# A change to a kernel

A Trainium2 kernel in raw Bass. Each change is traced through the code before it is run; then its result is given, and at the end why.

## The inputs

From the reference program:

~~~python
kernel_name = 'mk_hybrid_d2_jaxref_r4_899c4c'
~~~

The reference program's inputs, by name, type and shape:

~~~text
L0_attn_a_x: float32 [1, 2048, 512]
L0_attn_a_W_in: float32 [512, 512]
L0_attn_a_b_in: float32 [512]
L0_attn_a_W_gx: float32 [8, 64, 32]
L0_attn_a_b_gx: float32 [8, 32]
L0_attn_a_W_ga: float32 [8, 64, 32]
L0_attn_a_b_ga: float32 [8, 32]
L0_attn_a_a_real: float32 [256]
L0_attn_a_a_imag: float32 [256]
L0_attn_a_W_out: float32 [512, 512]
L0_attn_a_b_out: float32 [512]
L0_attn_b_Wdt: float32 [512, 512]
L0_attn_b_bdt: float32 [512]
L0_attn_b_Wb: float32 [512, 512]
L0_attn_b_bb: float32 [512]
L0_attn_b_Wc: float32 [512, 512]
L0_attn_b_bc: float32 [512]
L0_attn_b_a_raw: float32 [512, 16]
L0_attn_b_B_base: float32 [512, 16]
L0_attn_b_C_base: float32 [512, 16]
L0_attn_b_D: float32 [512]
L0_ffn_weight: float32 [512, 512]
L0_ffn_bias: float32 [512]
L1_attn_a_Wq: float32 [512, 512]
L1_attn_a_bq: float32 [512]
L1_attn_a_Wk: float32 [512, 512]
L1_attn_a_bk: float32 [512]
L1_attn_a_Wv: float32 [512, 512]
L1_attn_a_bv: float32 [512]
L1_attn_a_Wo: float32 [512, 512]
L1_attn_a_bo: float32 [512]
L1_attn_a_spiral_weight: float32 [16]
L1_attn_a_helix_rotation: float32 [512]
L1_attn_b_qkv_w: float32 [6144, 512]
L1_attn_b_out_w: float32 [512, 2048]
L1_attn_b_gate_w: float32 [2048, 512]
L1_attn_b_norm_w: float32 [2048]
L1_ffn_router_weight: float32 [64, 512]
L1_ffn_gate_up_proj: float32 [64, 512, 384]
L1_ffn_down_proj: float32 [64, 192, 512]
~~~

## The kernel

This version passes the check below. Parts that the changes do not touch are left out, as marked.

~~~python
import math
from contextlib import ExitStack
import concourse.bass as bass
import concourse.mybir as mybir
F32 = mybir.dt.float32
BF16 = mybir.dt.bfloat16
I32 = mybir.dt.int32
U32 = mybir.dt.uint32
ALU = mybir.AluOpType
ACT = mybir.ActivationFunctionType
AX = mybir.AxisListType
P = 128
T = 2048
D = 512
TT = T // P
DT = D // P
NB = 512
TC = T // NB
# ... lines 19 to 27 left out
class Layer:
# ... lines 29 to 39 left out
    def sb(self, name, shape, dt=F32):
        return self.ctx.enter_context(self.nc.sbuf_tensor(f"{self.name}_{name}", shape, dt))
    def ps(self, name, shape, dt=F32):
        return self.ctx.enter_context(self.nc.psum_tensor(f"{self.name}_{name}", shape, dt))
    def sem(self, name):
        self.sems.append(self.nc.alloc_semaphore(f"{self.name}_{name}"))
# ... lines 46 to 48 left out
def setup(nc, g):
    with Layer(nc, "setup") as L:
        nothing = L.sb("nothing", [P, D + E_N])
# ... lines 52 to 54 left out
        def _(sp):
            sp.wait_ge(blank, 1)
            for s in range(SPARE // P):
                rows = slice(T + s * P, T + (s + 1) * P)
                sp.dma_start(g.z_dram[rows, :], nothing[:, :]).then_inc(cleared, 16)
                for x in range(2):
                    sp.dma_start(g.y_dram[x][rows, :], nothing[:, 0:D]).then_inc(cleared, 16)
# ... lines 62 to 90 left out
def normalized_features(nc, g, name, zt, weights=()):
    with Layer(nc, name) as L:
# ... lines 93 to 104 left out
        def _(dve):
# ... lines 106 to 111 left out
            with dve.Fori(0, TT // 2 - 1) as pair:
                for b in range(2):
                    dve.wait_ge(zt_done, pair * 2 + (b + 1))
                    normalize(pair * 2 + (2 + b), b)
        @block.tensor
        def _(pe):
# ... lines 118 to 126 left out
            with pe.Fori(0, TT // 2 - 1) as pair:
                for b in range(2):
                    transposes(pair * 2 + (2 + b), b, False)
        @block.scalar
        def _(act):
            norm.on_scalar(act)
            with act.Fori(0, TT // 2) as pair:
                for b in range(2):
                    act.wait_ge(zt_done, pair * 2 + b + 1)
                    nc.scalar.copy(zt[:, :, bass.ds((pair * 2 + b) * P, P)], zt_ps[:, b, :, :]).then_inc(zt_ready, 1)
# ... lines 137 to 175 left out
def lru(nc, g):
    TH = T // 2
    HT = TT // 2
    with Layer(nc, "lru") as L:
# ... lines 180 to 327 left out
        def _(act):
            A = nc.scalar
            link = Chain(act, act_chain)
            def root_of_variance(p):
                act.wait_ge(have_var, p + 1)
                A.activation(dev[:, 4 * p:4 * p + 4], dev[:, 4 * p:4 * p + 4], ACT.Sqrt).then_inc(have_dev, 1)
            def features(p):
                for i in range(4 * p, 4 * p + 4):
# ... lines 336 to 339 left out
                    A.copy(z[:, p % 2, :, i % 4 * P:(i % 4 + 1) * P], zy_ps[:, n % 2, :].rearrange("p (k c) -> p k c", c=P)).then_inc(zt_ready, 1)
            def weight_features():
                for k in range(DT):
                    act.wait_ge(zt_done, W_AT + k + 1)
                    A.copy(g.ffn_wt[:, k, :], zy_ps[:, (W_AT + k) % 2, :]).then_inc(zt_ready, 1)
            def inputs_out(b, fs):
                for f in fs:
                    n = DT * b + f
                    act.wait_ge(x_done, n + 1)
                    A.activation(xh[:, f, b * NB:(b + 1) * NB], x_ps[:, n % 2, :], ACT.Identity, bias=b_in[:, f:f + 1]).then_inc(x_out, 1)
            def gates_out(b):
                for n in range(4):
                    act.wait_ge(g_done, 4 * b + n + 1)
                    A.activation(gates[:, n // 2, n % 2, b * NB:(b + 1) * NB], g_ps[:, n, :], ACT.Sigmoid,
                                 bias=b_g[:, n // 2, n % 2:n % 2 + 1]).then_inc(g_out, 1)
            def sizes(t, r):
                cols = slice(t * TH, (t + 1) * TH)
                act.wait_ge(dve_step, after_vector(t, f"th{r}"))
                link(A.activation(size[r], gates[:, 1, r, cols], ACT.Exp, scale=fall[:, r:r + 1]))
                link(A.activation(gates[:, 1, r, cols], gates[:, 1, r, cols], ACT.Exp, scale=fall2[:, r:r + 1]))
                act.sem_inc(act_step, 1)
            def own_turn(t, r):
                act.wait_ge(dve_step, after_vector(t, f"own{r}"))
                link(A.activation(cos_own[r], sin_own[r], ACT.Abs))
                link(A.activation(sin_own[r], sin_own[r], ACT.Sin))
                link(A.activation(cos_own[r], cos_own[r], ACT.Sin, scale=-1.0, bias=half_pi[:, 0:1]))
                act.sem_inc(act_step, 1)
            def sum_turn(t, r):
                act.wait_ge(dve_step, after_vector(t, f"sum{r}"))
                link(A.activation(cos_sum[r], sin_sum[r], ACT.Abs))
                link(A.activation(sin_sum[r], sin_sum[r], ACT.Sin))
                link(A.activation(cos_sum[r], cos_sum[r], ACT.Sin, scale=-1.0, bias=half_pi[:, 0:1]))
                act.sem_inc(act_step, 1)
            def squares(t, r):
                link(A.activation(th[r], sin_own[r], ACT.Square))
                act.sem_inc(act_step, 1)
            def parts(t, r):
                cols = slice(t * TH, (t + 1) * TH)
                act.wait_ge(dve_step, after_vector(t, f"mix{r}"))
                link(A.activation(sin_own[r], th[r], ACT.Square, bias=1.0))
                link(A.activation(gates[:, 1, r, cols], cos_own[r], ACT.Square))
                link(A.activation(th[r], th[r], ACT.Identity, bias=1.0))
                act.sem_inc(act_step, 1)
            def absolute(t, r):
                act.wait_ge(dve_step, after_vector(t, f"norm{r}"))
                link(A.activation(sin_own[r], sin_own[r], ACT.Sqrt))
                act.sem_inc(act_step, 1)
            def root(t, r):
                act.wait_ge(dve_step, after_vector(t, f"real{r}"))
                link(A.activation(th[r], sin_own[r], ACT.Ln, scale=0.5))
                link(A.activation(th[r], th[r], ACT.Exp, scale=-0.5))
                link(A.activation(sin_own[r], sin_own[r], ACT.Sqrt, scale=0.5))
# ... lines 392 to 402 left out
            link(A.activation(fall[:, :], a_real[:, :], ACT.Abs))
            link(A.activation(fall[:, :], fall[:, :], ACT.Exp, scale=-1.0))
            link(A.activation(fall[:, :], fall[:, :], ACT.Ln, bias=1.0))
# ... lines 406 to 443 left out
        def _(dve):
# ... lines 445 to 488 left out
            def angles(t, r):
# ... lines 490 to 494 left out
                for c in range(TH // NB):
                    cols = slice(c * NB, (c + 1) * NB)
# ... lines 497 to 507 left out
            def gate_and_unwind(t, r):
                cols = slice(t * TH, (t + 1) * TH)
# ... lines 510 to 531 left out
            def wind(t, r):
                cols = slice(t * TH, (t + 1) * TH)
# ... lines 534 to 536 left out
            def recur(t, r):
                cols = slice(t * TH, (t + 1) * TH)
# ... lines 539 to 606 left out
def ffn(nc, g, name):
    with Layer(nc, name) as L:
# ... lines 609 to 622 left out
        def _(dve):
# ... lines 624 to 631 left out
            with dve.Fori(0, TT // 2 - 1) as pair:
                for b in range(2):
                    i = pair * 2 + b
# ... lines 635 to 657 left out
        def _(pe):
# ... lines 659 to 672 left out
            with pe.Fori(0, TT // 2 - 1) as pair:
                for b in range(2):
                    product(pair * 2 + b, b)
                    transposes(pair * 2 + (2 + b), b)
# ... lines 677 to 679 left out
        def _(act):
            norm.on_scalar(act)
            with act.Fori(0, TT // 2) as pair:
                for b in range(2):
                    act.wait_ge(zt_done, pair * 2 + b + 1)
# ... lines 685 to 687 left out
def ssm(nc, g):
    with nc.sbuf_tensor("ssm_u", [P, DT, T], F32) as u:
        normalized_features(nc, g, "ssma", u)
        ssm_scan(nc, g, "ssmb", u)
def ssm_scan(nc, g, name, u):
    with Layer(nc, name) as L:
# ... lines 694 to 782 left out
        def _(act):
# ... lines 784 to 786 left out
            link(nc.scalar.activation(rate[:, :, :], rate[:, :, :], ACT.Exp, scale=-1.0))
# ... lines 788 to 791 left out
            def evacuate(e, tq):
                m = e * TC + tq
                cols = slice(tq * NB, (tq + 1) * NB)
# ... lines 795 to 806 left out
                nc.scalar.activation(soft[:, b, :], soft[:, b, :], ACT.Exp, scale=-1.0).then_inc(soft_step, 1)
# ... lines 808 to 813 left out
            def fade(e, n):
# ... lines 815 to 817 left out
                nc.scalar.activation(decay[:, s % RING, :], dt[:, e % 2, :], ACT.Exp, scale=rate[:, e, n:n + 1]).then_inc(decay_done, 1)
# ... lines 819 to 832 left out
        def _(dve):
# ... lines 834 to 841 left out
            def gain_in(e, tq):
                m = e * TC + tq
                cols = slice(tq * NB, (tq + 1) * NB)
# ... lines 845 to 849 left out
            def chunk(e, tq):
                m = e * TC + tq
                cols = slice(tq * NB, (tq + 1) * NB)
# ... lines 853 to 866 left out
            def outputs(e):
# ... lines 868 to 871 left out
                for t in range(TC):
                    cols = slice(t * NB, (t + 1) * NB)
# ... lines 874 to 903 left out
HEADS = 16
DH = D // HEADS
QH = P // DH
def attention(nc, g):
    with ExitStack() as ctx:
# ... lines 909 to 912 left out
        rows = ctx.enter_context(nc.sbuf_tensor("att_rows", [P, T], BF16))
        negp = ctx.enter_context(nc.sbuf_tensor("att_negp", [P, QH, P], BF16))
        with ExitStack() as inner:
            z = inner.enter_context(nc.sbuf_tensor("att_z", [P, DT, T], F32))
            wt = [inner.enter_context(nc.sbuf_tensor(f"att_wt{j}", [P, DT, D], F32)) for j in range(3)]
            normalized_features(nc, g, "atta", z, tuple(zip(("L1_attn_a_Wq", "L1_attn_a_Wk", "L1_attn_a_Wv", "L1_attn_a_Wo"), (*wt, wo))))
            attention_inputs(nc, g, "attb", z, wt, q, k, v, rows, negp)
        attention_heads(nc, g, "attc", q, k, v, rows, negp)
        project_and_add(nc, g, "atte", q, wo, g.dram["L1_attn_a_bo"])
def split_maxima(V, dve, neg, left_step, negp, peak, n, done):
    V.tensor_reduce(neg[:, :], peak.rearrange("p i h b -> p (i h) b"), axis=AX.X, op=ALU.max, negate=True).then_inc(left_step, 1)
    dve.wait_ge(left_step, 2 * n + 1)
    negs = neg[:, :].rearrange("p (i h) -> p i h", h=QH)
    parts = negp[:, :, :].rearrange("p i (h r) -> p i h r", r=DH)
# ... lines 927 to 929 left out
def attention_inputs(nc, g, name, z, wt, q, k, v, rows, negp):
    with Layer(nc, name) as L:
# ... lines 932 to 938 left out
        peak = L.sb("peak", [P, 2, QH, QH, TC])
        neg = L.sb("neg", [P, QH * QH])
        p_ps = L.ps("p_ps", [P, 2, NB])
        mx_ps = L.ps("mx_ps", [P, QH, NB])
        r_ps = L.ps("r_ps", [P, NB])
        r16 = r_ps[:, :].bitcast(BF16)[:, 0:NB].rearrange("p (i c) -> p i c", c=P)
        (loaded, chain, reduced, angles, consts, done, out, cleared, mx_done, mx_used, left_step, neg_done, rows_done, rows_ready) = (
            L.sem(s) for s in ("loaded", "chain", "reduced", "angles", "consts", "done", "out", "cleared", "mx_done", "mx_used",
# ... lines 947 to 956 left out
        UNITS = TT * TC
        HALVES = 2 * (len(blocks) - FIRST)
        units_after = [UNITS * (h + 1) // HALVES for h in range(HALVES)]
        @block.sync
        def _(sp):
# ... lines 962 to 967 left out
            for h in range(HEADS):
                r = (h % QH) * DH
                sp.dma_start(spiral[r:r + DH, h // QH:h // QH + 1],
                             g.dram["L1_attn_a_spiral_weight"][h:h + 1].partition_broadcast(DH)).then_inc(loaded, 16)
# ... lines 972 to 976 left out
        def _(pe):
# ... lines 978 to 993 left out
            def maxima(u):
                i, b = u // TC, u % TC
                for h in range(QH):
                    if u >= 1 and h % 2 == 0:
                        pe.wait_ge(mx_used, 2 * u - 1 + h // 2)
                    own = slice(h * DH, (h + 1) * DH)
                    ins = nc.tensor.matmul(mx_ps[:, h, :], q[own, 0, i * P:(i + 1) * P], k[own, 0, b * NB:(b + 1) * NB],
                                           start=True, stop=True)
                    if h % 2 == 1:
                        ins.then_inc(mx_done, 1)
            def turn_rows(tb):
# ... lines 1005 to 1007 left out
                for i in range(QH):
# ... lines 1009 to 1012 left out
            pe.wait_ge(out, FIRST)
            u = 0
            for h in range(HALVES):
                product(FIRST + h // 2, range(h % 2 * 2, h % 2 * 2 + 2))
                if units_after[h] > u:
                    maxima(u)
                    if u % 16 == 2 and u > 16:
                        turn_rows(u // 16 - 1)
                    u += 1
            turn_rows(TC - 1)
        @block.scalar
        def _(act):
            act.wait_ge(reduced, 1)
            nc.scalar.activation(scale[:, 1, :], rot[:, :], ACT.Sin).then_inc(angles, 1)
            nc.scalar.activation(tmp[:, :], rot[:, :], ACT.Abs).then_inc(angles, 1)
            act.wait_ge(angles, 2)
            nc.scalar.activation(scale[:, 0, :], tmp[:, :], ACT.Sin, scale=-1.0, bias=half_pi[:, 0:1]).then_inc(angles, 1)
            act.wait_ge(consts, 1)
            for n in range(QK_BLOCKS):
                j, f, t = blocks[n]
                act.wait_ge(done, n + 1)
                nc.scalar.activation(qk[j][:, f, t * NB:(t + 1) * NB], p_ps[:, n % 2, :], ACT.Identity, scale=scale[:, j, f:f + 1],
                                     bias=b_qk[:, j, f:f + 1]).then_inc(out, 1)
        @block.vector
        def _(dve):
            link = Chain(dve, chain)
            V = nc.vector
            dve.wait_ge(loaded, 16 * N_PAR)
            link(V.memset(half_pi[:, :], math.pi / 2))
            link(V.tensor_scalar(tmp[:, :], rot[:, :], 1.0 / TWO_PI, ROUND, ALU.mult, ALU.add))
            link(V.tensor_scalar(tmp[:, :], tmp[:, :], ROUND, -TWO_PI, ALU.subtract, ALU.mult))
            link(V.tensor_tensor(rot[:, :], rot[:, :], tmp[:, :], ALU.add))
            V.tensor_scalar(rot[:, :], rot[:, :], PI_BELOW, -PI_BELOW, ALU.min, ALU.max).then_inc(reduced, 1)
            dve.wait_ge(angles, 3)
            link(V.tensor_scalar(spiral[:, :], spiral[:, :], 1.0 / math.sqrt(DH), None, ALU.mult))
            link(V.tensor_tensor(scale[:, 0, :], scale[:, 0, :], spiral[:, :], ALU.mult))
            V.tensor_tensor(b_qk[:, :, :], b_qk[:, :, :], scale[:, :, :], ALU.mult).then_inc(consts, 1)
            dve.wait_ge(cleared, 1)
            def peaks(u):
                i, b = u // TC, u % TC
                tb = u // 16
                for hp in range(2):
                    dve.wait_ge(mx_done, 2 * u + hp + 1)
                    V.tensor_reduce(peak[:, tb % 2, i % QH, 2 * hp:2 * hp + 2, b], mx_ps[:, 2 * hp:2 * hp + 2, :],
                                    axis=AX.X, op=ALU.max).then_inc(mx_used, 1)
                if u % 16 == 15:
                    dve.wait_ge(mx_used, 2 * (u + 1))
                    if tb >= 1:
                        dve.wait_ge(rows_done, tb)
                    split_maxima(V, dve, neg, left_step, negp, peak[:, tb % 2], tb, neg_done)
            def value_tile(n):
                i = blocks[n][1]
                dve.wait_ge(done, n + 1)
                V.tensor_tensor(v[:, i, :], p_ps[:, n % 2, :], bv[:, :], ALU.add).then_inc(v_out, 1)
            def rows_out(tb):
                dve.wait_ge(rows_done, tb + 1)
                V.tensor_copy(rows[:, tb * NB:(tb + 1) * NB], r16.rearrange("p i c -> p (i c)")).then_inc(rows_ready, 1)
            u = 0
            for h in range(HALVES):
                if h % 2 == 1 and FIRST + h // 2 >= QK_BLOCKS:
                    value_tile(FIRST + h // 2)
                if units_after[h] > u:
                    peaks(u)
                    if u % 16 == 2 and u > 16:
                        rows_out(u // 16 - 1)
                    u += 1
            rows_out(TC - 1)
def attention_heads(nc, g, name, q, k, v, rows, negp):
    with Layer(nc, name) as L:
        LAG = 2
        UNITS = TT * TC
        ALL = DT * UNITS
        NP = 4
        SUMMED = (7, 8, 14, 15)
        POOLED = [i for i in range(TT) if i not in SUMMED]
        prob = L.sb("prob", [P, NP, QH, NB])
        acc = L.sb("acc", [P, 2, QH, NB])
        zsum = L.sb("zsum", [P, NB])
        tot = L.sb("tot", [P, NB])
# ... lines 1092 to 1098 stand in the diff
         sum_step) = (
            L.sem(s) for s in ("ones_ready", "s_done", "exp_done", "mx_done", "mx_used", "mx_step", "pv_done", "z_done", "pool_done",
                               "left_step", "neg_done", "o_out", "o_used", "sum_step"))
        vector_done = L.sem("vector_done")
        block = L.block()
        o_bank = ps[:, 7, :]
        def uses_of(U):
            f, w = U // UNITS, U % UNITS
            got = ["A", "B"] if f < DT - 1 else []
            if U >= LAG:
                done = (U - LAG) % TT
                if done == SUMMED[1]:
                    got.append("Z")
                if done == TT - 1:
                    got.append("F")
            if w % TT == 2 and ((f < DT - 1 and w > TT) or (f > 0 and w == 2)):
                got.append("R")
            return got
        use_at, n_use = {}, 0
        for U in range(ALL + LAG):
            for kind in uses_of(U):
                use_at[U, kind] = n_use
                n_use += 1
        LAST_GROUP = (DT - 1) * UNITS
        USES_BEFORE = min(n for (U, kind), n in use_at.items() if U >= LAST_GROUP)
        def use_banks(U, kind):
            if U >= LAST_GROUP:
                return 6
            return 3 + 2 * (use_at[U, kind] % 2)
        def rows_block(U):
            f, w = U // UNITS, U % UNITS
            return (f * TC + w // TT - 1) if w > TT else (f * TC - 1)
        def sums_after(U):
            n, i = U // TT, U % TT
            return 2 * n + (1 if i in SUMMED[:2] else 2)
        def summed_by(U):
            n, at = U // TT, POOLED.index(U % TT)
            if U < LAST_GROUP:
                return pool_done, n * len(POOLED) + at + 1
            return vector_done, (n - (DT - 1) * TC) * len(POOLED) + at + 1
        @block.gpsimd
        def _(pool):
            pool.memset(ones[:, :], 1.0).then_inc(ones_ready, 1)
            pool.memset(ones16[:, :], 1.0).then_inc(ones_ready, 1)
            for n in range((DT - 1) * TC):
                for at, i in enumerate(POOLED):
                    if at == 0:
                        continue
                    U = n * TT + i
                    pool.wait_ge(exp_done, (U + 1) * QH)
                    if at == 1 and n >= 2:
                        pool.wait_ge(z_done, 2 * (n - 1))
                    if at >= 2:
                        pool.wait_ge(pool_done, n * len(POOLED) + at)
                    before = prob[:, (U - 1) % NP, :, :] if at == 1 else acc[:, n % 2, :, :]
                    pool.tensor_tensor(acc[:, n % 2, :, :], before, prob[:, U % NP, :, :], ALU.add).then_inc(pool_done, 2 if at == 1 else 1)
        @block.tensor
        def _(pe):
            def take(U, kind):
                n = use_at[U, kind]
                if U >= LAST_GROUP:
                    pe.wait_ge(mx_used, n)
                elif n >= 2:
                    pe.wait_ge(mx_used, n - 1)
                return use_banks(U, kind)
            def score_bank(n):
                if n < QH * LAST_GROUP:
                    if n >= 3:
                        pe.wait_ge(exp_done, n - 2)
                    return n % 3
                at = n - QH * LAST_GROUP
                if at < 3:
                    pe.wait_ge(exp_done, n - 2)
                elif at < 6:
                    pe.wait_ge(mx_used, USES_BEFORE)
# ... lines 1174 to 1179 stand in the diff
                keys, cols = slice(i * P, (i + 1) * P), slice(t * NB, (t + 1) * NB)
                banks = []
                for h in heads:
                    banks.append(score_bank(QH * U + h))
                    own = slice(h * DH, (h + 1) * DH)
                    nc.tensor.matmul(ps[:, banks[-1], :], ones16[own, :], rows[own, cols], start=True, stop=False)
# ... lines 1186 to 1200 stand in the diff
                    pe.wait_ge(exp_done, (U + 1) * QH)
                    if i == 0 and U >= TT:
                        pe.wait_ge(o_out, U // TT)
                cols = slice(0, NB) if half is None else slice(half * NB // 2, (half + 1) * NB // 2)
                for h in range(QH):
                    at = (f * QH + h) * DH
                    last = nc.tensor.matmul(o_bank[h * DH:(h + 1) * DH, cols], v[:, i, at:at + DH], prob[:, U % NP, h, cols],
                                            start=(i == 0), stop=(i == TT - 1), skip_group_check=True)
                if half != 0:
                    last.then_inc(pv_done, 1)
            def sums(U, kind):
                n = U - LAG
                bank = take(U, kind)
                sources = [prob[:, (n - 1) % NP, :, :], prob[:, n % NP, :, :]]
                if kind == "F":
                    sem, count = summed_by(n - n % TT + POOLED[-1])
                    pe.wait_ge(sem, count)
                    sources.append(acc[:, n // TT % 2, :, :])
                for at, src in enumerate(sources):
                    for h in range(QH):
                        last = nc.tensor.matmul(ps[h * DH:(h + 1) * DH, bank, :], ones[:, :], src[:, h, :],
                                                start=(at == 0), stop=(at == len(sources) - 1), skip_group_check=True)
                last.then_inc(z_done, 1)
            def turn_rows(U):
                pe.wait_ge(neg_done, rows_block(U) + 1)
                bank = take(U, "R")
                to = ps[:, bank, :].bitcast(BF16)[:, 0:NB].rearrange("p (i c) -> p i c", c=P)
                for i in range(QH):
                    last = nc.tensor.transpose(to[:, i, :], negp[:, i, :], g.ident16[:, :])
                last.then_inc(mx_done, 1)
            pe.wait_ge(ones_ready, 2)
            for U in range(ALL + LAG):
                if UNITS <= U < ALL:
                    f, w = U // UNITS, U % UNITS
                    if w == 0:
                        pe.wait_ge(mx_step, f * TC - 1)
# ... lines 1237 to 1248 stand in the diff
                    if U < ALL:
                        scores(U, range(QH))
                    values(U - LAG, None)
                for kind in uses_of(U):
                    if kind in "ZF":
                        sums(U, kind)
                    elif kind == "R":
                        turn_rows(U)
        @block.scalar
        def _(act):
            def exponentials(U):
                if U >= NP:
                    act.wait_ge(pv_done, U - NP + 1)
                    if (U - NP) % TT in SUMMED:
                        act.wait_ge(z_done, sums_after(U - NP))
                    else:
                        sem, count = summed_by(U - NP)
                        act.wait_ge(sem, count)
                for h in range(QH):
# ... lines 1268 to 1274 stand in the diff
                    act.wait_ge(o_used, n - 1)
                nc.scalar.copy(o_raw[:, n % 2, :], o_bank).then_inc(o_out, 1)
            for U in range(ALL + LAG):
                if U < ALL:
                    exponentials(U)
                if U >= LAG and (U - LAG) % TT == TT - 1:
                    output((U - LAG) // TT)
# ... lines 1282 to 1294 stand in the diff
                n = f * TC + w // TT
                dve.wait_ge(mx_used, use_at[U, "B"] + 1)
                if n >= 1:
                    dve.wait_ge(mx_step, n)
                split_maxima(V, dve, neg, left_step, negp, peak[:, w // TT % 2], n, neg_done)
            def rows_out(U):
                tb = rows_block(U) % TC
                dve.wait_ge(mx_done, use_at[U, "R"] + 1 - z_before[U, "R"])
                source = ps[:, use_banks(U, "R"), :].bitcast(BF16)[:, 0:NB]
                V.tensor_copy(rows[:, tb * NB:(tb + 1) * NB], source).then_inc(mx_used, 1)
                dve.wait_ge(mx_used, use_at[U, "R"] + 1)
                dve.sem_inc(mx_step, 1)
            def sums_out(U, kind):
                n = (U - LAG) // TT
                bank = use_banks(U, kind)
                if kind == "Z":
                    dve.wait_ge(z_done, 2 * n + 1)
                    V.tensor_copy(zsum[:, :], ps[:, bank, :]).then_inc(mx_used, 1)
                    return
                dve.wait_ge(z_done, 2 * n + 2)
                dve.wait_ge(mx_used, use_at[U, "F"])
                V.tensor_tensor(tot[:, :], ps[:, bank, :], zsum[:, :], ALU.add).then_inc(mx_used, 1)
                dve.wait_ge(mx_used, use_at[U, "F"] + 1)
                V.reciprocal(tot[:, :], tot[:, :]).then_inc(sum_step, 1)
                dve.wait_ge(sum_step, n + 1)
                dve.wait_ge(o_out, n + 1)
                f, t = n // TC, n % TC
                V.tensor_tensor(q[:, f, t * NB:(t + 1) * NB], o_raw[:, n % 2, :], tot[:, :], ALU.mult).then_inc(o_used, 1)
            def add(U):
                n, at = U // TT, POOLED.index(U % TT)
                dve.wait_ge(exp_done, (U + 1) * QH)
                if at == 1:
                    dve.wait_ge(z_done, 2 * (n - 1))
                else:
                    dve.wait_ge(vector_done, summed_by(U)[1] - 1)
                before = prob[:, (U - 1) % NP, :, :] if at == 1 else acc[:, n % 2, :, :]
                V.tensor_tensor(acc[:, n % 2, :, :], before, prob[:, U % NP, :, :], ALU.add).then_inc(vector_done, 2 if at == 1 else 1)
            z_before, zs = {}, 0
            for U in range(ALL + LAG):
                for kind in uses_of(U):
                    z_before[U, kind] = zs
                    zs += kind in "ZF"
            for U in range(ALL + LAG):
                if LAST_GROUP <= U < ALL and U % TT in POOLED[1:]:
# ... lines 1339 to 1347 stand in the diff
                        rows_out(U)
                    else:
                        sums_out(U, kind)
E_N = 64
TOP = 8
CAP = 256
IN = 192
TAIL = IN - P
GE = 8
GROUPS = E_N // GE
SA = P // GE
SB = CAP // SA
NOWHERE = 4096.0
PW = 4
SPARE = 2 * P
def moe(nc, g, name, last):
    with Layer(nc, name + "w") as W:
        index = W.sb("index", [P, E_N, 2], U32)
        wgu = W.sb("wgu", [P, PW, 2, DT, 2 * IN])
        wd = W.sb("wd", [P, PW, 2, D])
        wd_tail = W.sb("wd_tail", [P, PW, D])
        w_loaded = [W.sem(f"w_loaded{r}") for r in range(PW)]
        wgu_dram = g.dram["L1_ffn_gate_up_proj"].rearrange("e (k p) f -> p e k f", p=P)
        wd_dram = g.dram["L1_ffn_down_proj"].rearrange("e p d -> p e d")
        def load_pair(sp, j):
            r = j % PW
            sp.dma_start(wgu[:, r, :, :, :], wgu_dram[:, 2 * j:2 * j + 2, :, :]).then_inc(w_loaded[r], 16)
            sp.dma_start(wd[:, r, :, :], wd_dram[0:P, 2 * j:2 * j + 2, :]).then_inc(w_loaded[r], 16)
            for x in range(2):
                sp.dma_start(wd_tail[x * TAIL:(x + 1) * TAIL, r, :], wd_dram[P:IN, 2 * j + x, :]).then_inc(w_loaded[r], 16)
        with nc.sbuf_tensor(f"{name}_logits", [P, TT, E_N], F32) as logits:
            moe_logits(nc, g, name + "a", logits, load_pair)
            moe_routing(nc, g, name + "b", logits, index)
        moe_experts(nc, g, name + "c", index, wgu, wd, wd_tail, w_loaded, load_pair, last)
def moe_logits(nc, g, name, logits, load_pair):
    NZ = 4
    NB_ROWS = 4
    with Layer(nc, name) as L:
        norm = Norm(L, nc, g)
        z = L.sb("z", [P, NZ, D])
        nothing = L.sb("nothing", [P, NB_ROWS, D])
        blank = L.sem("blank")
        zt = L.sb("zt", [P, 2, D])
        rw = L.sb("rw", [E_N, D])
        rwt = L.sb("rwt", [P, DT, E_N])
        zt_ps = L.ps("zt_ps", [P, 2, D])
        rwt_ps = L.ps("rwt_ps", [P, DT, E_N])
        lg_ps = L.ps("lg_ps", [P, 2, NB])
        z_ready, zt_done, zt_ready, lg_ready, lg_used, rw_loaded, rwt_done, rwt_ready, x_saved = (
            L.sem(s) for s in ("z_ready", "zt_done", "zt_ready", "lg_ready", "lg_used", "rw_loaded", "rwt_done", "rwt_ready", "x_saved"))
        z_saved = [L.sem(f"z_saved{b}") for b in range(NZ)]
        block = L.block()
        z_rows = g.z_dram[0:T, 0:D].rearrange("(i p) d -> p i d", p=P)
        @block.sync
        def _(sp):
            sp.dma_start(rw[:, :], g.dram["L1_ffn_router_weight"]).then_inc(rw_loaded, 16)
            sp.dma_start(g.y_dram[0][0:T, :].rearrange("(i p) d -> p i d", p=P), g.X[:, :, :]).then_inc(x_saved, 16)
            sp.wait_ge(blank, 1)
            for i in range(0, TT, NB_ROWS):
                sp.dma_start(g.y_dram[1][i * P:(i + NB_ROWS) * P, :].rearrange("(i p) d -> p i d", p=P), nothing[:, :, :]).then_inc(x_saved, 16)
            for r in range(TT // NZ):
                for b in range(NZ):
                    sp.wait_ge(z_ready, r * NZ + b + 1)
                    sp.dma_start(z_rows[:, r * NZ + b, :], z[:, b, :]).then_inc(z_saved[b], 16)
            for j in range(PW):
                load_pair(sp, j)
            for b in range(NZ):
                sp.wait_ge(z_saved[b], 16 * (TT // NZ))
            sp.wait_ge(x_saved, 16 * (1 + TT // NB_ROWS))
        @block.gpsimd
        def _(pool):
            pool.memset(nothing[:, :, :], 0.0).then_inc(blank, 1)
        @block.vector
        def _(dve):
            norm.on_vector(dve)
            for i in range(TT + NZ):
                if i >= NZ:
                    dve.wait_ge(lg_ready, i - NZ + 1)
                    nc.vector.tensor_copy(logits[:, i - NZ, :], lg_ps[:, i % 2, 0:E_N]).then_inc(lg_used, 1)
# ... lines 1427 to 1467 left out
def moe_routing(nc, g, name, logits, index):
    with Layer(nc, name) as L:
# ... lines 1470 to 1486 left out
        tri16, ones16 = L.sb("tri16", [P, P], BF16), L.sb("ones16", [P, P], BF16)
# ... lines 1488 to 1491 left out
        same_i, same = L.sb("same_i", [P, GE], I32), L.sb("same", [P, GE])
        own = L.sb("own", [P, GE])
# ... lines 1494 to 1503 left out
        (consts, chain, less_max, exps, counted, pos_done, eq_a_ready, eq_b_ready, by_part_ready, by_tile_ready, slots_done, split_ready,
         lanes_done, lanes_used, part_done, share_ready, share_saved) = (
            L.sem(s) for s in ("consts", "chain", "less_max", "exps", "counted", "pos_done", "eq_a_ready", "eq_b_ready",
# ... lines 1507 to 1516 left out
        def _(pool):
            link = Chain(pool, consts)
            link(pool.memset(tri[:, :], 1.0))
            link(pool.memset(ones16[:, :], 1.0))
# ... lines 1521 to 1530 left out
            link(pool.memset(own[:, :], 1.0))
            link(pool.affine_select(out=own[:, :], in_=own[:, :], compare_op=ALU.is_ge, fill=0.0, base=0,
                                    pattern=[[-SA, GE]], channel_multiplier=1))
            link(pool.affine_select(out=own[:, :], in_=own[:, :], compare_op=ALU.is_ge, fill=0.0, base=SA - 1,
# ... lines 1535 to 1537 left out
        def _(dve):
# ... lines 1539 to 1554 left out
            V.tensor_tensor(share[:, :, :], logits[:, :, :], best[:, :, 0:1].to_broadcast([P, TT, E_N]), ALU.subtract).then_inc(less_max, 1)
# ... lines 1556 to 1572 left out
            def digits(w):
                b, es = w % 2, slice(w * EP, (w + 1) * EP)
# ... lines 1575 to 1594 left out
            def gathered_lanes(q):
                dve.wait_ge(lanes_done, q + 1)
                link(V.tensor_tensor(moved[:, q % 2, :].rearrange("p (s b e) -> p s b e", s=2, e=GE),
                                     lane_ps[:, q % 2, 0, :].rearrange("p (s b e) -> p s b e", s=2, e=GE),
                                     own[:, :].rearrange("p (o b u) -> p o b u", o=1, u=1).to_broadcast([P, 2, SB // 2, GE]), ALU.mult))
# ... lines 1600 to 1629 left out
        def _(act):
            act.wait_ge(less_max, 1)
            nc.scalar.activation(share[:, :, :], share[:, :, :], ACT.Exp).then_inc(exps, 1)
# ... lines 1633 to 1639 left out
        def _(pe):
            pe.wait_ge(consts, N_CONSTS)
            pe.wait_ge(counted, 1)
            for h in range(2):
                ts = slice(h * TT // 2, (h + 1) * TT // 2)
                nc.tensor.matmul(pos_ps[:, ts, :], tri16[:, :], taken16[:, ts, :], start=True, stop=False)
                last = nc.tensor.matmul(pos_ps[:, ts, :], ones16[:, :], before16[:, ts, :], start=False, stop=True)
            last.then_inc(pos_done, 1)
            def slots(q):
# ... lines 1649 to 1651 left out
                for i in range(TT):
                    for at, rhs in enumerate((by_part, eq_b)):
                        last = nc.tensor.matmul(slot_ps[:, q % 2, 0, :], eq_a[:, b, i, q % QP, :, :], rhs[:, b, i, q % QP, :, :],
                                                start=(i == 0 and at == 0), stop=(i == TT - 1 and at == 1))
# ... lines 1656 to 1672 left out
def moe_experts(nc, g, name, index, wgu, wd, wd_tail, w_loaded, load_pair, last):
    with Layer(nc, name) as L:
# ... lines 1675 to 1700 left out
        def _(sp):
# ... lines 1702 to 1706 left out
            for r in range(TT // NR):
                tiles = slice(r * NR, (r + 1) * NR)
                for to, rows in ((g.X, g.y_dram[0]), (second, g.y_dram[1])):
                    sp.dma_start(to[:, tiles, :], rows[r * NR * P:(r + 1) * NR * P, :].rearrange("(i p) d -> p i d", p=P)).then_inc(back[r], 16)
# ... lines 1711 to 1747 left out
        def _(pe):
# ... lines 1749 to 1776 left out
            def outer(j):
                pe.wait_ge(h_ready, 3 * j + 3)
                for s in range(2):
                    cols = slice(s * P, (s + 1) * P)
# ... lines 1781 to 1785 left out
                    for x in range(2):
                        y = 4 * j + 2 * s + x
                        rows = slice(x * TAIL, (x + 1) * TAIL)
                        nc.tensor.matmul(ye_ps[:, y % 3, :], h[rows, j % 2, 2, cols], wd_tail[rows, j % PW, :],
# ... lines 1790 to 1862 left out
LD = 64
# ... lines 1864 to 1873 left out
def linear_attention(nc, g):
    with nc.sbuf_tensor("lin_squares", [P, T], F32) as squares:
        with nc.sbuf_tensor("lin_z", [P, DT, T], F32) as z:
# ... lines 1877 to 1879 left out
def linear_heads(nc, g, name, z, squares):
    with Layer(nc, name) as L:
# ... lines 1882 to 1910 left out
        names = ("w_taken", "pr_done", "pr_out", "consts", "tables0", "tables", "qd_done", "s_done", "aw_done", "tr_done",
                 "kt_done", "kv_done", "state_done", "o_done", "o_out", "gated_done", "sq_step", "sq_done",
                 "norm_loaded", "osb_used", "state_step", "act_passed")
        S = {n: L.sem(n) for n in names}
        (w_taken, pr_done, pr_out, consts, tables0, tables, qd_done, s_done, aw_done, tr_done, kt_done, kv_done,
# ... lines 1916 to 1991 left out
        def _(pe):
# ... lines 1993 to 2007 left out
            def keys_first(n, b, q):
# ... lines 2009 to 2012 left out
                for r in range(TQ):
                    cols = slice(q * NB + r * CH, q * NB + (r + 1) * CH)
                    for hh in range(2):
                        rows = slice(hh * LD, (hh + 1) * LD)
                        last = nc.tensor.matmul(s_ps[:, hh, r * CH:(r + 1) * CH], proj[b][rows, 1, cols], proj[b][rows, 0, cols],
                                                start=True, stop=True)
                last.then_inc(s_done, 1)
                pe.wait_ge(kt_done, m + 1)
                for r in range(TQ):
                    cols = slice(q * NB + r * CH, q * NB + (r + 1) * CH)
# ... lines 2023 to 2031 left out
            def outputs(n, b, q):
# ... lines 2033 to 2036 left out
                for r in range(TQ):
                    for hh in range(2):
                        rows = slice(hh * LD, (hh + 1) * LD)
                        last = nc.tensor.matmul(out[rows, r * CH:(r + 1) * CH], vt[b][:, q * TQ + r, rows], aw[:, hh, r * CH:(r + 1) * CH],
# ... lines 2041 to 2066 left out
        def _(act):
            def table(n, b):
                for hh in range(2):
                    nc.scalar.activation(dd[:, b, hh, :], dist[:, :], ACT.Exp, scale=slope_all[:, bass.ds(n * 2 + hh, 1)]).then_inc(tables, 1)
                nc.scalar.activation(qdec[:, b, :], since[:, :], ACT.Exp, scale=slope_own[:, bass.ds(n, 1)]).then_inc(tables, 1)
# ... lines 2072 to 2098 left out
            nc.scalar.activation(sdec[:, :], slope_own[:, :], ACT.Exp, scale=float(CH)).then_inc(tables0, 1)
            for h in range(LH):
                nc.scalar.activation(kdec[:, h:h + 1], until[:, h:h + 1], ACT.Exp, scale=slope_all[:, h:h + 1]).then_inc(tables0, 1)
# ... lines 2102 to 2118 left out
        def _(dve):
# ... lines 2120 to 2127 left out
            def update(n, q):
                m = n * TC + q
                dve.wait_ge(kv_done, m + 2)
                for r in range(TQ - 1 if q == TC - 1 else TQ):
# ... lines 2132 to 2134 left out
                    for hh in range(2):
                        rows = slice(hh * LD, (hh + 1) * LD)
                        new, old = state[rows, (c + 1) % SLOTS, rows], state[rows, c % SLOTS, rows]
                        if c == 0:
                            ins = V.tensor_copy(new, kv_ps[rows, r, rows])
                        else:
                            ins = V.scalar_tensor_tensor(out=new, in0=old, scalar=sdec[rows, bass.ds(n, 1)], in1=kv_ps[rows, r, rows],
# ... lines 2142 to 2145 left out
            def body(n, r, b, more):
                dve.wait_ge(pr_out, n * PIECES + (PIECES + 2))
                dve.wait_ge(tables, n * 3 + 3)
                for q in range(TC):
                    m = n * TC + q
                    cols = slice(q * NB, (q + 1) * NB)
                    V.tensor_tensor(qd[:, :].rearrange("p (c i) -> p c i", i=CH), proj[b][:, 0, cols].rearrange("p (c i) -> p c i", i=CH),
                                    qdec[:, b, :].rearrange("p (o i) -> p o i", o=1).to_broadcast([P, TQ, CH]), ALU.mult).then_inc(qd_done, 1)
                    dve.wait_ge(s_done, m + 1)
# ... lines 2155 to 2164 left out
def linear_outputs(nc, g, name, squares):
# ... lines 2166 to 2168 left out
    with Layer(nc, name) as L:
# ... lines 2170 to 2184 left out
        def _(sp):
            for j in range(4):
                fs = slice(j * WF, (j + 1) * WF)
# ... lines 2188 to 2300 left out
~~~

## The check

Each version is built for the chip and then run in the instruction-level simulator with its race detector on. The run must end, and the outputs must be finite and agree with the reference within bounds. A version can fail by a data race, a semaphore race, a deadlock, NaN or inf, wrong values, a read of memory that it has not written, or a refusal by the build. The simulator fills memory that was never written with NaN and refuses most reads of bytes that still belong to an earlier tile.

## Change 1, to the kernel above

~~~diff
--- before.py
+++ after.py
@@ -1092,7 +1092,8 @@
         o_raw = L.sb("o_raw", [P, 2, NB])
         ones = L.sb("ones", [P, DH])
         ones16 = L.sb("ones16", [P, P], BF16)
-        peak = L.sb("peak", [P, 2, QH, QH, TC])
+        peak = L.sb("peak", [P, 2, QH, QH, 2 * TC])
+        HALF = NB // 2
         neg = L.sb("neg", [P, QH * QH])
         ps = L.ps("ps", [P, 8, NB])
         (ones_ready, s_done, exp_done, mx_done, mx_used, mx_step, pv_done, z_done, pool_done, left_step, neg_done, o_out, o_used,
@@ -1174,6 +1175,18 @@
                 else:
                     pe.wait_ge(exp_done, n - 5)
                 return at % 6
+            def half_scores(U, half, pair):
+                f, w = U // UNITS, U % UNITS
+                t, i = w // TT, w % TT
+                keys, cols = slice(i * P, (i + 1) * P), slice(t * NB + half * HALF, t * NB + (half + 1) * HALF)
+                bank = score_bank(QH * U + 2 * half + pair)
+                for x in range(2):
+                    own = slice((2 * pair + x) * DH, (2 * pair + x + 1) * DH)
+                    nc.tensor.matmul(ps[:, bank, x * HALF:(x + 1) * HALF], ones16[own, :], rows[own, cols], start=True, stop=False)
+                for x in range(2):
+                    own = slice((2 * pair + x) * DH, (2 * pair + x + 1) * DH)
+                    last = nc.tensor.matmul(ps[:, bank, x * HALF:(x + 1) * HALF], k[own, f, keys], q[own, f, cols], start=False, stop=True)
+                last.then_inc(s_done, 1)
             def scores(U, heads):
                 f, w = U // UNITS, U % UNITS
                 t, i = w // TT, w % TT
@@ -1186,15 +1199,15 @@
                 for h, bank in zip(heads, banks):
                     own = slice(h * DH, (h + 1) * DH)
                     nc.tensor.matmul(ps[:, bank, :], k[own, f, keys], q[own, f, cols], start=False, stop=True).then_inc(s_done, 1)
-            def maxima(U, kind, heads):
+            def maxima(U, bank, half, pair):
                 f, w = U // UNITS + 1, U % UNITS
                 i, b = w // TC, w % TC
-                bank = take(U, kind)
-                for h in heads:
-                    own = slice(h * DH, (h + 1) * DH)
-                    last = nc.tensor.matmul(ps[:, bank + h % 2, :], q[own, f, i * P:(i + 1) * P], k[own, f, b * NB:(b + 1) * NB],
-                                            start=True, stop=True)
-                last.then_inc(mx_done, 1)
+                for x in range(2):
+                    own = slice((2 * pair + x) * DH, (2 * pair + x + 1) * DH)
+                    last = nc.tensor.matmul(ps[:, bank + x, pair * HALF:(pair + 1) * HALF], q[own, f, i * P:(i + 1) * P],
+                                            k[own, f, b * NB + half * HALF:b * NB + (half + 1) * HALF], start=True, stop=True)
+                if pair == 0:
+                    last.then_inc(mx_done, 1)
             def values(U, half):
                 f, i = U // UNITS, U % TT
                 if half == 0 or half is None:
@@ -1237,12 +1250,18 @@
                     elif w == UNITS - TT:
                         pe.wait_ge(mx_step, f * TC)
                 if U < LAST_GROUP:
-                    scores(U, (0, 1))
-                    maxima(U, "A", (2, 3))
+                    half_scores(U, 0, 0)
+                    bank = take(U, "A")
+                    maxima(U, bank, 0, 1)
+                    half_scores(U, 0, 1)
+                    maxima(U, bank, 0, 0)
                     if U >= LAG and (U - LAG) % TT:
                         values(U - LAG, 0)
-                    scores(U, (2, 3))
-                    maxima(U, "B", (0, 1))
+                    half_scores(U, 1, 0)
+                    bank = take(U, "B")
+                    maxima(U, bank, 1, 1)
+                    half_scores(U, 1, 1)
+                    maxima(U, bank, 1, 0)
                     if U >= LAG:
                         values(U - LAG, 1 if (U - LAG) % TT else None)
                 else:
@@ -1268,7 +1287,12 @@
                     n = QH * U + h
                     at = n - QH * LAST_GROUP
                     act.wait_ge(s_done, n + 1)
-                    nc.scalar.activation(prob[:, U % NP, h, :], ps[:, n % 3 if at < 0 else at % 6, :], ACT.Exp).then_inc(exp_done, 1)
+                    if at < 0:
+                        half, pair = h // 2, h % 2
+                        nc.scalar.activation(prob[:, U % NP, 2 * pair:2 * pair + 2, half * HALF:(half + 1) * HALF],
+                                             ps[:, n % 3, :].rearrange("p (x c) -> p x c", x=2), ACT.Exp).then_inc(exp_done, 1)
+                    else:
+                        nc.scalar.activation(prob[:, U % NP, h, :], ps[:, at % 6, :], ACT.Exp).then_inc(exp_done, 1)
             def output(n):
                 act.wait_ge(pv_done, (n + 1) * TT)
                 if n >= 2:
@@ -1282,13 +1306,14 @@
         @block.vector
         def _(dve):
             V = nc.vector
-            def peaks(U, kind, hp):
+            def peaks(U, kind, half):
                 f, w = U // UNITS, U % UNITS
                 i, b = w // TC, w % TC
                 n = use_at[U, kind]
                 dve.wait_ge(mx_done, n + 1 - z_before[U, kind])
                 bank = use_banks(U, kind)
-                V.tensor_reduce(peak[:, w // TT % 2, i % QH, 2 * hp:2 * hp + 2, b], ps[:, bank:bank + 2, :],
+                V.tensor_reduce(peak[:, w // TT % 2, i % QH, :, 2 * b + half].rearrange("p (r x) -> p r x", x=2),
+                                ps[:, bank:bank + 2, :].rearrange("p x (r c) -> p r x c", r=2),
                                 axis=AX.X, op=ALU.max).then_inc(mx_used, 1)
             def split(U):
                 f, w = U // UNITS, U % UNITS
@@ -1339,9 +1364,9 @@
                     add(U)
                 for kind in uses_of(U):
                     if kind == "A":
-                        peaks(U, "A", 1)
+                        peaks(U, "A", 0)
                     elif kind == "B":
-                        peaks(U, "B", 0)
+                        peaks(U, "B", 1)
                         if U % TT == TT - 1:
                             split(U)
                     elif kind == "R":
~~~

### Trace

1. The diff, hunk by hunk.
- `peak` grows to `[P, 2, QH, QH, 2 * TC]`, and `HALF = 256` is new.
- `half_scores` is new. It writes two heads into one score bank, 256 columns each, and increments `s_done` once.
- `maxima` takes its bank from the caller, computes one head pair over 256 keys, and increments `mx_done` only for `pair == 0`.
- The PE loop for `U < LAST_GROUP` has four `half_scores`, four `maxima` and two `take` calls.
- Scalar: one Exp covers two heads by 256 columns when `at < 0`.
- Vector: `peaks(U, kind, half)` reduces four heads and writes column `2 * b + half`. A is now half 0 and B is half 1.

2. Sizes. `QH = 128 // 32 = 4` and `TC = 4`. `peak` goes from 2·4·4·4·4 = 512 B to 1024 B per partition, which is small growth. Its last index reaches 2·3+1 = 7 of 8. `split_maxima` regroups "p i h b -> p (i h) b" and reduces b, now 8 long, into 16 values, matching `neg`.

3. Does `peaks` map heads correctly? `maxima` writes head 2·pair+x at bank+x, columns pair·256. The input view "p x (r c) -> p r x c" has shape [128, 2, 2, 256] with r = pair. The output view is [128, 2, 2] over head = 2r+x. They agree. VectorE may read PSUM, and the destination is in SBUF. All eight entries of each row are written: halves 0 and 1 for b = 0..3.

4. Semaphores of the maxima. Per U, use A increments `mx_done` once after `maxima(U, bank, 0, 1)` and then `maxima(U, bank, 0, 0)`, and use B does the same. Matmuls complete in program order, so the increment covers both pairs. `take` waits `mx_used >= n - 1`: at n = 2 it waits for 1, so use 0 has left banks 3 and 4. At n = 3 it waits for 2, freeing banks 5 and 6. The vector side still increments `mx_used` once per use. `split` waits `use_at[U, "B"] + 1` and therefore covers both halves. These counts hold.

5. Score counts. At U = 0 the indices are n = 0, 1, 2, 3, for (half, pair) = (0,0), (0,1), (1,0), (1,1). Banks are 0, 1, 2, 0. For n = 3, `pe.wait_ge(exp_done, 1)` frees bank 0. At U = 5, n = 20..23 uses banks 2, 0, 1, 2 with waits 18..21. Scalar has `half, pair = h // 2, h % 2`, the same mapping. The source view [128, 2, 256] fits `prob[:, U % NP, 2 * pair:2 * pair + 2, half...]`. After four Exps all of `prob` is written, and `values` waits for `(U + 1) * QH`. At the last such U, n = QH·LAST_GROUP − 1. The following group's first three scores still wait for `n - 2`, and its full-width form is unchanged. No deadlock shows here.

6. Which PE tiles does `half_scores` use? For pair 0, x = 0 the operands start at partition 0 with K = 32, so row tile 0. For x = 1 they start at partition 32, so row tile 1. Both outputs are `ps[:, bank, x * HALF:(x + 1) * HALF]`: same bank, all four quadrants, disjoint columns. The instructions are adjacent, and nothing waits between them. The Trainium skill's PSUM page states that different row tiles may not access one bank at once, that software must order them, and that such a pair raised PSUM_COLLISION at 4 or more fp32 columns. Here each has 256 columns.

7. Does in-order PE completion close this? The TensorE page has matmuls starting and ending in program order, yet those of different row groups run concurrently, starting about 4 ns apart. Order of completion does not stop the overlap. Disjoint columns do not help either, since the rule is by bank and quadrant. The removed path was different: `scores(U, (0, 1))` gave each head its own bank, and `scores` accumulates in that bank with the same row tile. So the old spacing is gone. This stays open as a bank conflict.

8. `maxima` has a related pattern. Head 2+x (row tiles 2, 3) and head x (row tiles 0, 1) write bank+x at different columns. Four matmuls of `half_scores` lie between, with no wait, so this pair is less tight than the one in step 6. Its groups are start and stop in one matmul, so no accumulation is lost.

9. Accumulation bits in `half_scores`. The first `start=True` (x = 0) clears the bank's bits and sets columns 0..255. The second `start=True` (x = 1) clears the whole 2 KiB bank on the same quadrants, then sets only 256..511. The x = 0 matmul with `start=False` then finds clear bits and overwrites, dropping the `ones16`·`rows` term. Heads 0 and 2 of each group lose their minus-maximum in every unit below `LAST_GROUP`, while x = 1 accumulates properly.

10. What would that do to values? The shift is common to all keys of a query, and the `sums` use the same `prob`, so it cancels in the normalisation unless Exp overflows or underflows. The printed lines do not give the score range, so inf is possible and not certain. The calls also lack `skip_group_check=True`, which `values` and `sums` carry, so a check on an open group could object as well. The behaviour of that check is not printed.

11. Weighing. Two faults sit in the first `half_scores(0, 0, 0)`. The second matmul writes a bank that another row tile is still writing, at the very first trip and on every schedule. The cleared bits act one instruction later, and their numerical effect partly cancels. The bank conflict is met first. The forecast is failure by a PSUM bank conflict, with an accumulation-group refusal or non-finite values as the alternatives.

Verdict before the run: it fails with a data race (chance of passing: 7 in 100).

### Result

The version failed with a data race.

~~~text
PsumBankConflict: PSUM bank conflict (core 0): PE WRITE(attc_ps) and the earlier PE WRITE(attc_ps) both use PSUM bank 0, partitions 0-31, and nothing orders them: the earlier instruction is PE instruction #1601 and engine PE is only synchronized with PE instructions through #1600. PSUM collision: two Tensor Engine matmuls from different row tiles (stationary operands at SBUF partitions 0 and 32, tiling mode 32x128) write the same PSUM bank quadrant (partitions 0-127 and 0-127) without ordering. The PE array runs different row tiles of one tiling mode concurrently; on trn2 this is NRT error 1004 (PSUM_COLLISION) at 4 or more fp32 columns per matmul and silently wrong sums at 1-2 columns.
Prior Instruction I-5591 :  PE Matmult wait:S[attc_ones_ready]>=2 out=[dt.float32@attc_ps_set:[[4096, 128], [1, 256]]] in=[dt.bfloat16@att_rows_set:[[2048, 32], [1, 256]], dt.bfloat16@attc_ones16_set:[[128, 32], [1, 128]]] start_tensor_calc=True stop_tensor_calc=False tile_size=(32, 128) tile_position=(0, 0) 
Current Instruction I-5592 :  PE Matmult out=[dt.float32@attc_ps_set+256:[[4096, 128], [1, 256]]] in=[dt.bfloat16@att_rows_set+65536:[[2048, 32], [1, 256]], dt.bfloat16@attc_ones16_set+4096:[[128, 32], [1, 128]]] start_tensor_calc=True stop_tensor_calc=False tile_size=(32, 128) tile_position=(32, 0) 
~~~

## Trying a fix

Step 6 names the fault: I-5591 and I-5592 are the x = 0 and x = 1 `ones16` matmuls, PE synchronized only through #1600. Steps 8 and 9 add `maxima` and lost bits. Finished, ordered heads cure these. Unlike step 3's view, `peaks` reads x, r but writes r, x, swapping heads 1 and 2.

~~~diff
--- before.py
+++ after.py
@@ -1102,4 +1102,5 @@
                                "left_step", "neg_done", "o_out", "o_used", "sum_step"))
         vector_done = L.sem("vector_done")
+        row_step = L.sem("row_step")
         block = L.block()
         o_bank = ps[:, 7, :]
@@ -1184,7 +1185,8 @@
                     own = slice((2 * pair + x) * DH, (2 * pair + x + 1) * DH)
                     nc.tensor.matmul(ps[:, bank, x * HALF:(x + 1) * HALF], ones16[own, :], rows[own, cols], start=True, stop=False)
-                for x in range(2):
-                    own = slice((2 * pair + x) * DH, (2 * pair + x + 1) * DH)
                     last = nc.tensor.matmul(ps[:, bank, x * HALF:(x + 1) * HALF], k[own, f, keys], q[own, f, cols], start=False, stop=True)
+                    if x == 0:
+                        last.then_inc(row_step, 1)
+                        pe.wait_ge(row_step, QH * U + 2 * half + pair + 1)
                 last.then_inc(s_done, 1)
             def scores(U, heads):
@@ -1313,5 +1315,5 @@
                 dve.wait_ge(mx_done, n + 1 - z_before[U, kind])
                 bank = use_banks(U, kind)
-                V.tensor_reduce(peak[:, w // TT % 2, i % QH, :, 2 * b + half].rearrange("p (r x) -> p r x", x=2),
+                V.tensor_reduce(peak[:, w // TT % 2, i % QH, :, 2 * b + half].rearrange("p (r x) -> p x r", x=2),
                                 ps[:, bank:bank + 2, :].rearrange("p x (r c) -> p r x c", r=2),
                                 axis=AX.X, op=ALU.max).then_inc(mx_used, 1)
~~~

Each head's two matmuls finish before the next row tile enters the bank, so its accumulation is complete when `start=True` clears the bits. The wait inside `half_scores(U, half, 1)` falls between the two `maxima` calls and orders them too. `row_step` rises by one per call, to 768 at the end, below the counts `s_done` already reaches. The remaining risks are the new access patterns of `peaks` and Exp, and a semaphore total that is not printed. A pass is likely. Chance of passing: 86 in 100.

The patched version produced NaN or inf.

~~~text
NonfiniteError: dt.float32@attc_ps_set+512:[[4096, 128], [1, 512]]_acted has 875 nonfinite elements, 1.33514404296875%
~~~

### A second try, on top of the first

The bank conflict is gone, so the ordering by `row_step` holds. The first try's cause was wrong about `peaks`, and its third edit made a new fault. The message names an Exp output, its input the 512 columns of `attc_ps` at offset 512, bank 1: 875 elements are not finite. The reduce reads "p x (r c) -> p r x c", so it delivers pair r, then x. The edit turned the output to "p (r x) -> p x r", so position (1, 0) stores head 2's maximum in entry 1, and (0, 1) stores head 1's in entry 2. From the second group on, heads 1 and 2 subtract each other's maximum, and Exp can overflow. The output has to return to order r, x, as step 3 holds; the matmul order stays.

~~~diff
--- before.py
+++ after.py
@@ -1315,5 +1315,5 @@
                 dve.wait_ge(mx_done, n + 1 - z_before[U, kind])
                 bank = use_banks(U, kind)
-                V.tensor_reduce(peak[:, w // TT % 2, i % QH, :, 2 * b + half].rearrange("p (r x) -> p x r", x=2),
+                V.tensor_reduce(peak[:, w // TT % 2, i % QH, :, 2 * b + half].rearrange("p (r x) -> p r x", x=2),
                                 ps[:, bank:bank + 2, :].rearrange("p x (r c) -> p r x c", r=2),
                                 axis=AX.X, op=ALU.max).then_inc(mx_used, 1)
~~~

Input and output of the reduce now both run over r, then x, so entry 2·r + x receives the maximum of head 2·pair + x, over both halves of the keys. Each shift then matches its own head, and the closed accumulation keeps that shift in every score. Counts and space do not change. The remaining risk is a fault later in the run, after the Exp that stopped this one. The swap explains the overflow well, so a pass is likely. Chance of passing: 90 in 100.

The patched version passed the check.

The run confirms `row_step` together with the original `peaks` view; the patched version was not run on a chip. It cures the fault and keeps the half-width layout, giving up the overlap of the two row tiles inside `half_scores`. The first try's "swapping heads 1 and 2" is false of the change: both views run r, then x. No run tested the order of the two matmuls per head apart from the wait. The wait after x = 0 also separates the two `maxima` calls; no run shows whether the check objects to that pair without it.

## Why change 1 failed

The rule is in the Trainium skill's PSUM page: matmuls from different row tiles of one tiling mode may not write one bank and quadrant unordered. Before the change each head had its own bank, and `score_bank` waited for the Exp that had read it, so one row tile owned the bank in between. `maxima` likewise gave each head of a use its own bank. A chip would be harmed: the page reports error 1004, measured at 4 or more fp32 columns per matmul, and these matmuls write 256.

The first try added a second fault. In a reduction the output's dimensions are matched to the input's by position, so both views have to name heads in the same order. With them crossed, heads 1 and 2 are shifted by each other's maximum, which bounds nothing, and Exp can overflow. Restoring that one view alone made the version pass.

The trace in hindsight. The forecast was right. Step 6 decided it; step 7 rightly refused disjoint columns and in-order completion as a defence, and step 3 holds, as the two runs with and without its view bear out. One detail of step 8 is false: from U = 1 on, and already at n = 3 in U = 0, the `half_scores` call between the two `maxima` calls does wait, through `pe.wait_ge(exp_done, n - 2)` in `score_bank`. That wait is for the Exp of score n - 3, which was issued before the first of the two `maxima` calls, so it does not order the pair and the concern of step 8 stands. The patched version passes without `skip_group_check=True` in `half_scores`, but there each group closes before the next opens, so whether a check would have objected to the open group of step 10 is not shown. The lost `ones16`·`rows` term of step 9 follows from the PSUM page but was not run, since the check stopped earlier, and the patched version no longer has it. The overflow that step 10 feared of a wrong shift fits the first try's non-finite values, though that run had another wrong shift, so it does not show what the lost term alone would do.

To carry over. When a change puts matmuls with K below 128 into one PSUM bank, compare the start partitions of their operands: different row tiles of one tiling mode writing one bank and quadrant need ordering between them even at disjoint columns, and a second `start=True` there clears the first group's bits, which loses its partial sum if that group is still open. Before the view of a reduction is changed, write out the dimension order of both sides.
